# A change to a kernel

A Trainium2 kernel in Tile for eight cores. Each change is traced through the code before it is run; then its result is given, and at the end why.

## The inputs

From the reference program:

~~~python
kernel_name = 'mk_decoder_postln_d1_seqx_r4_a57417'
~~~

The reference program's inputs, by name, type and shape, before any split over the cores:

~~~text
x: bfloat16 [16, 256, 256]
ctx_1024: bfloat16 [16, 77, 256]
L0_attn_w_qkv: bfloat16 [768, 256]
L0_attn_w_out: bfloat16 [256, 256]
L0_attn_b_out: bfloat16 [256]
L0_xattn_Wq: bfloat16 [256, 256]
L0_xattn_bq: bfloat16 [256]
L0_xattn_Wk: bfloat16 [256, 256]
L0_xattn_bk: bfloat16 [256]
L0_xattn_Wv: bfloat16 [256, 256]
L0_xattn_bv: bfloat16 [256]
L0_ffn_ln1_weight: bfloat16 [256]
L0_ffn_ln1_bias: bfloat16 [256]
L0_ffn_ln2_weight: bfloat16 [256]
L0_ffn_ln2_bias: bfloat16 [256]
L0_ffn_qkv_weight: bfloat16 [384, 256]
L0_ffn_proj_weight: bfloat16 [256, 256]
L0_ffn_router_weight: bfloat16 [8, 256]
L0_ffn_moe_w1: bfloat16 [8, 256, 512]
L0_ffn_moe_w2: bfloat16 [8, 512, 256]
~~~

## The kernel

This version passes the check below.

~~~python
import numpy as np
import ml_dtypes
from concourse import mybir, bass
BF = mybir.dt.bfloat16
F32 = mybir.dt.float32
U32 = mybir.dt.uint32
AF = mybir.ActivationFunctionType
ALU = mybir.AluOpType
AX = mybir.AxisListType
EPS = 1e-5
ALL = [list(range(8))]
def input_shard_spec():
    b = ("core_a", "core_b", "hbm")
    return {"x": (b, None, None), "ctx_1024": (b, None, None)}
def _constants():
    p = np.arange(128)
    ident = np.eye(128)
    hmask = (p[:, None] // 16 == p[None, :] // 16).astype(np.float64)
    jt = np.arange(64) // 16
    kmask = np.where(p[:, None] < 64, 0.25, 1.0) * (p[:, None] // 16 % 4 == jt[None, :])
    seq = np.array([2 * (o % 8) + o // 8 for o in range(16)])
    neg = np.zeros((128, 128))
    neg[:16, :] = np.where(seq[:, None] > seq[p % 16][None, :], -1e30, 0.0)
    hot = np.zeros((128, 512))
    hot[:16, :] = np.arange(16)[:, None] == (np.arange(512)[None, :] % 16)
    cb = np.concatenate([hmask, kmask, neg, hot], 1).astype(ml_dtypes.bfloat16)
    eps = np.tile(np.array([[EPS, EPS * EPS, 1e-6, -1.0]]), (128, 1))
    iota = np.tile(np.arange(8)[None, :], (128, 1))
    cf = np.concatenate([eps, iota], 1).astype(np.float32)
    return ident.astype(ml_dtypes.bfloat16), cb, cf
def kernel(tc, ins, outs):
    nc = tc.nc
    out = outs[0]
    V, A, T, P, SP = nc.vector, nc.scalar, nc.tensor, nc.gpsimd, nc.sync
    id_np, cb_np, cf_np = _constants()
    id_d = nc.inline_tensor(id_np, name="id_tab")
    cb_d = nc.inline_tensor(cb_np, name="cb_tab")
    cf_d = nc.inline_tensor(cf_np, name="cf_tab")
    with (
        tc.sbuf_pool(name="sb", bufs=1) as sb,
        tc.sbuf_pool(name="wk", bufs=2) as wk,
        tc.psum_pool(name="ps", bufs=1) as pp,
    ):
        def psA(name, shape, dt=F32):
            return pp.tile(shape, dt, tag="A", bufs=3, name=name)
        def psH(name, shape, dt=F32):
            return pp.tile(shape, dt, tag="H", bufs=3, name=name)
        def psY(name, shape, dt=F32):
            return pp.tile(shape, dt, tag="Y", bufs=2, name=name)
        turn = [0]
        def psB(name, shape, dt=F32):
            turn[0] += 1
            return (psY if turn[0] % 5 in (2, 4) else psH)(name, shape, dt)
        t_in = sb.tile
        ident_t = t_in([128, 128], BF, name="ident")
        x_sb = t_in([128, 2, 2, 256], BF, name="x_sb")
        wkv = t_in([128, 4, 256], BF, name="wkv")
        wqq = t_in([128, 2, 256], BF, name="wqq")
        cb = t_in([128, 832], BF, name="cb")
        cf = t_in([128, 12], F32, name="cf")
        ctx = t_in([77, 2, 256], BF, name="ctx")
        wq = t_in([128, 2, 256], BF, name="wq")
        wkk = t_in([128, 2, 256], BF, name="wkk")
        wv = t_in([128, 2, 256], BF, name="wv")
        wo = t_in([128, 2, 256], BF, name="wo")
        vec = t_in([10, 128], BF, name="vec")
        brow = t_in([1, 2, 256], BF, name="brow")
        wf = t_in([128, 3, 256], BF, name="wf")
        wp = t_in([128, 2, 256], BF, name="wp")
        wr = t_in([8, 256], BF, name="wr")
        w1 = t_in([128, 8, 2, 512], BF, name="w1")
        w2 = t_in([128, 8, 4, 256], BF, name="w2")
        def rows(k):
            return ins[k].rearrange("(t p) c -> p t c", p=128)
        A.dma_start(out=ident_t[:], in_=id_d[:, :])
        SP.dma_start(out=x_sb[:, 0], in_=ins["x"][:, 0:128, :].rearrange("s p c -> p s c"))
        A.dma_start(out=wkv[:], in_=rows("L0_attn_w_qkv")[:, 2:6])
        SP.dma_start(out=x_sb[:, 1], in_=ins["x"][:, 128:256, :].rearrange("s p c -> p s c"))
        A.dma_start(out=wqq[:], in_=rows("L0_attn_w_qkv")[:, 0:2])
        SP.dma_start(out=cf[:], in_=cf_d[:, :])
        SP.dma_start(out=cb[:], in_=cb_d[:, :])
        SP.dma_start(out=wo[:], in_=rows("L0_attn_w_out"))
        SP.dma_start(out=wkk[:], in_=rows("L0_xattn_Wk"))
        SP.dma_start(out=wq[:], in_=rows("L0_xattn_Wq"))
        SP.dma_start(out=ctx[:], in_=ins["ctx_1024"].rearrange("s k c -> k s c"))
        P.dma_start(out=brow[:, 0, :], in_=ins["L0_attn_b_out"].rearrange("(o c) -> o c", o=1))
        for i, k in enumerate(["L0_xattn_bq", "L0_ffn_ln1_weight", "L0_ffn_ln1_bias", "L0_ffn_ln2_weight", "L0_ffn_ln2_bias"]):
            P.dma_start(out=vec[2 * i:2 * i + 2, :], in_=ins[k].rearrange("(t p) -> t p", p=128))
        P.dma_start(out=brow[:, 1, :], in_=ins["L0_xattn_bv"].rearrange("(o c) -> o c", o=1))
        SP.dma_start(out=wv[:], in_=rows("L0_xattn_Wv"))
        SP.dma_start(out=wf[:], in_=rows("L0_ffn_qkv_weight"))
        SP.dma_start(out=wp[:], in_=rows("L0_ffn_proj_weight"))
        SP.dma_start(out=wr[:], in_=ins["L0_ffn_router_weight"][:, :])
        for e in range(0, 8, 2):
            SP.dma_start(out=w1[:, e:e + 2], in_=ins["L0_ffn_moe_w1"][e:e + 2].rearrange("e (t p) f -> p e t f", p=128))
            SP.dma_start(out=w2[:, e:e + 2], in_=ins["L0_ffn_moe_w2"][e:e + 2].rearrange("e (t p) c -> p e t c", p=128))
        ident = ident_t[:]
        hmask = cb[:, 0:128]
        kmask = cb[:, 128:192]
        negm = cb[0:16, 192:320]
        hot = cb[0:16, 320:832]
        eps1 = cf[:, 0:1]
        eps2 = cf[:, 1:2]
        eps6 = cf[:, 2:3]
        neg1 = cf[:, 3:4]
        iota8 = cf[:, 4:12]
        A.preload_act_table_set("natural_log_exp_and_others")
        wz = t_in([128, 256], BF, name="wz")
        V.memset(wz[:], 0.5)
        onest = t_in([128, 512], BF, name="onest")
        V.memset(onest[:], 1.0)
        ones = onest[0:1, 0:128]
        mhalf = t_in([128, 8], F32, name="mhalf")
        P.memset(mhalf[:], -0.5)
        ebase = t_in([128, 8], F32, name="ebase")
        P.memset(ebase[:], float(np.e))
        identf_t = t_in([128, 128], F32, name="identf")
        P.tensor_copy(identf_t[:], ident)
        identf = identf_t[:]
        pw = psA("pw", [128, 256])
        for i in range(14):
            T.matmul(pw[:], wz[:, 0:128], wz[:], start=True, stop=True)
        nr = [t_in([128, 2, 256], BF, name=f"nr{h}") for h in range(2)]
        xr = [t_in([128, 2, 256], F32, name=f"xr{h}") for h in range(2)]
        every = [[t_in([128, 8, 256], BF, name=f"every{h}{s}") for s in range(2)] for h in range(2)]
        ev = [0]
        def evac(o, i):
            ev[0] ^= 1
            if ev[0]:
                V.tensor_copy(o, i)
            else:
                A.copy(o, i)
        with tc.collective(
            replica_groups=ALL,
            shared_outs=[t[:] for t in (*nr, *xr, *every[0], *every[1])],
            sems=9,
        ) as cc:
            xT = t_in([128, 2, 512], BF, name="xT")
            for h in range(2):
                pt = psA("pt", [128, 2, 256], BF)
                for s in range(2):
                    for kt in range(2):
                        T.transpose(pt[:, kt, s * 128:(s + 1) * 128], x_sb[:, h, s, kt * 128:(kt + 1) * 128], ident)
                evac(xT[:, :, h * 256:(h + 1) * 256], pt[:])
            wkvT = t_in([128, 2, 512], BF, name="wkvT")
            for kt in range(2):
                pt = psB("ptw", [128, 512], BF)
                for o in range(4):
                    T.transpose(pt[:, o * 128:(o + 1) * 128], wkv[:, o, kt * 128:(kt + 1) * 128], ident)
                evac(wkvT[:, kt, :], pt[:])
            wqT = t_in([128, 2, 256], BF, name="wqT")
            pt = psB("ptw", [128, 2, 256], BF)
            for kt in range(2):
                for o in range(2):
                    T.transpose(pt[:, kt, o * 128:(o + 1) * 128], wqq[:, o, kt * 128:(kt + 1) * 128], ident)
            evac(wqT[:], pt[:])
            def elu1(dst, src):
                e = wk.tile([128, 512], BF, name="elu_e", tag="elu_e")
                A.activation(e[:], src, AF.Exp, bias=neg1)
                V.scalar_tensor_tensor(dst, e[:], 1.0, src, ALU.min, ALU.max)
            k_sb = [t_in([128, 2, 256], BF, name=f"k_sb{h}") for h in range(2)]
            v_sb = [t_in([128, 2, 256], BF, name=f"v_sb{h}") for h in range(2)]
            qT = t_in([128, 2, 512], BF, name="qT")
            for h in range(2):
                pk = psB("pk", [128, 512])
                T.matmul(pk[:], ones, onest[0:1, :], start=True, stop=False, skip_group_check=True)
                for s in range(2):
                    t = (2 * h + s) * 128
                    for kt in range(2):
                        T.matmul(pk[:, s * 256:(s + 1) * 256], xT[:, kt, t:t + 128], wkvT[:, kt, 0:256], start=False, stop=kt == 1, skip_group_check=True)
                elu1(k_sb[h][:].rearrange("p s c -> p (s c)"), pk[:])
            for h in range(2):
                pvv = psA("pvv", [128, 2, 256])
                for s in range(2):
                    t = (2 * h + s) * 128
                    for kt in range(2):
                        T.matmul(pvv[:, s, :], xT[:, kt, t:t + 128], wkvT[:, kt, 256:512], start=kt == 0, stop=kt == 1)
                evac(v_sb[h][:], pvv[:])
            for h in range(2):
                pq = psB("pq", [128, 2, 256])
                T.matmul(pq[:].rearrange("p a t -> p (a t)"), ones, onest[0:1, :], start=True, stop=False, skip_group_check=True)
                for hh in range(2):
                    for kt in range(2):
                        T.matmul(pq[:, hh, :], wqT[:, kt, hh * 128:(hh + 1) * 128], xT[:, kt, h * 256:(h + 1) * 256], start=False, stop=kt == 1, skip_group_check=True)
                elu1(qT[:, h], pq[:].rearrange("p a t -> p (a t)"))
            pks = psA("pks", [128, 4, 128])
            pkv = psA("pkv", [128, 4, 128])
            for dst, rhs in ((pks, None), (pkv, v_sb)):
                for s in range(2):
                    for hh in range(2):
                        c = slice(hh * 128, (hh + 1) * 128)
                        for h in range(2):
                            r = onest[:, 0:128] if rhs is None else rhs[h][:, s, c]
                            T.matmul(dst[:, 2 * s + hh, :], k_sb[h][:, s, c], r, start=h == 0, stop=h == 1)
            ksm = t_in([128, 4, 128], BF, name="ksm")
            kvm = t_in([128, 4, 128], BF, name="kvm")
            V.tensor_tensor(ksm[:], pks[:], hmask.unsqueeze(1).to_broadcast([128, 4, 128]), ALU.mult)
            V.tensor_tensor(kvm[:], pkv[:], hmask.unsqueeze(1).to_broadcast([128, 4, 128]), ALU.mult)
            oT = t_in([128, 2, 2, 256], BF, name="oT")
            def linear(h, ps):
                pd = ps("pd", [128, 2, 2, 128])
                pn = ps("pn", [128, 2, 2, 128])
                for i, (dst, m) in enumerate(((pd, ksm), (pn, kvm))):
                    for hh in range(2):
                        for s in range(2):
                            t = (2 * hh + s) * 128
                            T.matmul(dst[:, hh, s, :], m[:, 2 * s + hh, :], qT[:, h, t:t + 128], start=True, stop=True)
                    if i == 0:
                        yield
                yield
                z = wk.tile([128, 512], F32, name="z", tag="z")
                A.activation(z[:], pd[:].rearrange("p a s t -> p (a s t)"), AF.Ln, bias=eps6)
                A.activation(z[:], z[:], AF.Exp, scale=-1.0)
                yield
                V.tensor_tensor(oT[:, h].rearrange("p a t -> p (a t)"), pn[:].rearrange("p a s t -> p (a s t)"), z[:], ALU.mult)
            woT = t_in([128, 2, 256], BF, name="woT")
            wvT = t_in([128, 2, 256], BF, name="wvT")
            def transposed(src, dst, ps):
                pt = ps("ptw", [128, 2, 256], BF)
                for kt in range(2):
                    for o in range(2):
                        T.transpose(pt[:, kt, o * 128:(o + 1) * 128], src[:, o, kt * 128:(kt + 1) * 128], ident)
                A.copy(dst[:], pt[:])
            ctxT = t_in([128, 2, 154], BF, name="ctxT")
            vT = t_in([128, 10], F32, name="vT")
            vTb = t_in([128, 10], BF, name="vTb")
            mth = t_in([128, 2, 256], BF, name="mth")
            mtl = t_in([128, 2, 256], BF, name="mtl")
            vvh = t_in([128, 2], BF, name="vvh")
            vvl = t_in([128, 2], BF, name="vvl")
            gh = t_in([128, 2, 154], BF, name="gh")
            gl = t_in([128, 2, 154], BF, name="gl")
            vrh = t_in([1, 154], BF, name="vrh")
            vrl = t_in([1, 154], BF, name="vrl")
            def key_prep():
                transposed(wo, woT, psY)
                pt = psH("ptw", [128, 2, 2, 78], BF)
                for kt in range(2):
                    for s in range(2):
                        T.transpose(pt[:, kt, s, 0:77], ctx[:, s, kt * 128:(kt + 1) * 128], ident[0:77, 0:77])
                V.tensor_copy(ctxT[:].rearrange("p a (s k) -> p a s k", s=2), pt[:, :, :, 0:77])
                pt = psH("ptw", [128, 10], BF)
                T.transpose(pt[:], vec[:, :], ident[0:10, 0:10])
                V.tensor_copy(vTb[:], pt[:])
                V.tensor_copy(vT[:], pt[:])
                yield
                pm = psH("pm", [128, 2, 256])
                for ct in range(2):
                    for d in range(2):
                        T.matmul(pm[:, ct, :], wkk[:, d, ct * 128:(ct + 1) * 128], wq[:, d, :], start=d == 0, stop=d == 1)
                yield
                A.copy(mth[:], pm[:])
                yield
                V.tensor_tensor(mtl[:], pm[:], mth[:], ALU.subtract)
                yield
                puv = psH("puv", [128, 2])
                for ct in range(2):
                    for d in range(2):
                        T.matmul(puv[:, ct:ct + 1], wkk[:, d, ct * 128:(ct + 1) * 128], vTb[:, d:d + 1], start=d == 0, stop=d == 1)
                pg = psH("pg", [128, 2, 154])
                for ct in range(2):
                    n = 0
                    for w in (mth, mtl):
                        for c2 in range(2):
                            T.matmul(pg[:, ct, :], w[:, c2, ct * 128:(ct + 1) * 128], ctxT[:, c2, :], start=n == 0, stop=n == 3)
                            n += 1
                yield
                V.tensor_copy(vvh[:], puv[:])
                V.tensor_tensor(vvl[:], puv[:], vvh[:], ALU.subtract)
                yield
                A.copy(gh[:], pg[:])
                yield
                V.tensor_tensor(gl[:], pg[:], gh[:], ALU.subtract)
                yield
                pr = psH("pr", [1, 154])
                n = 0
                for w in (vvh, vvl):
                    for c2 in range(2):
                        T.matmul(pr[:], w[:, c2:c2 + 1], ctxT[:, c2, :], start=n == 0, stop=n == 3)
                        n += 1
                yield
                A.copy(vrh[:], pr[:])
                V.tensor_tensor(vrl[:], pr[:], vrh[:], ALU.subtract)
            def moments(srcs, nm):
                n = len(srcs)
                st = wk.tile([128, n, 6], F32, name="st" + nm, tag="st", bufs=4)
                mv = wk.tile([128, n, 2], F32, name="mv" + nm, tag="mv", bufs=6)
                for i, src in enumerate(srcs):
                    V.bn_stats(st[:, i, :], src)
                for i in range(n):
                    V.bn_aggr(mv[:, i, :], st[:, i, :])
                return mv
            def neg_mr(mv, r, nm):
                nb = wk.tile([128, 2, 1], F32, name="nb" + nm, tag="nb", bufs=4)
                V.scalar_tensor_tensor(nb[:], mv[:, :, 0:1], -1.0, r, ALU.mult, ALU.mult)
                return nb
            x2f = t_in([128, 2, 2, 256], F32, name="x2f")
            ns = [t_in([128, 2, 256], BF, name=f"ns{h}") for h in range(2)]
            xs = [t_in([128, 2, 256], F32, name=f"xs{h}") for h in range(2)]
            vh = t_in([77, 2, 256], BF, name="vh")
            vl = t_in([77, 2, 256], BF, name="vl")
            def value_prep():
                transposed(wv, wvT, psH)
                yield
                pv = psY("pv", [77, 2, 256])
                for s in range(2):
                    for c2 in range(2):
                        T.matmul(pv[:, s, :], ctxT[:, c2, s * 77:(s + 1) * 77], wvT[:, c2, :], start=c2 == 0, stop=False)
                    T.matmul(pv[:, s, :], onest[0:1, 0:77], brow[:, 1, :], start=False, stop=True)
                A.copy(vh[:], pv[:])
                yield
                V.tensor_tensor(vl[:], pv[:], vh[:], ALU.subtract)
            def send(h):
                cc.remote_dma_broadcast_einops(nr[h][:], ns[h][:], remote_sem=cc.sems[2 * h], rearrange="R (b S) t c -> S (R b) t c")
                cc.remote_dma_broadcast_einops(xr[h][:], xs[h][:], remote_sem=cc.sems[2 * h + 1], rearrange="R (b S) t c -> S (R b) t c")
                cc.wait_inc(cc.sems[2 * h], 16, acquire=[nr[h][:]])
                cc.wait_inc(cc.sems[2 * h + 1], 16, acquire=[xr[h][:]])
            def stage2(h, ps):
                py = [ps("py", [128, 256]) for s in range(2)]
                for s in range(2):
                    T.matmul(py[s][:], ident, x_sb[:, h, s, :], start=True, stop=False)
                    T.matmul(py[s][:], ones, brow[:, 0, :], start=False, stop=False)
                    for hh in range(2):
                        T.matmul(py[s][:], oT[:, h, hh, s * 128:(s + 1) * 128], woT[:, hh, :], start=False, stop=hh == 1)
                yield
                mv = moments([py[0][:], py[1][:]], "1")
                yield
                r = wk.tile([128, 2, 1], F32, name="r1", tag="r1")
                A.activation(r[:], mv[:, :, 1:2], AF.Ln, bias=eps1)
                A.activation(r[:], r[:], AF.Exp, scale=-0.5)
                yield
                nb = neg_mr(mv, r[:], "1")
                yield
                V.tensor_scalar(x2f[:, h, 0, :], py[0][:], mv[:, 0, 0:1], r[:, 0], ALU.subtract, ALU.mult)
                A.activation(x2f[:, h, 1, :], py[1][:], AF.Identity, bias=nb[:, 1], scale=r[:, 1])
                yield
                px = ps("px", [128, 2, 2, 128])
                for s in range(2):
                    for kt in range(2):
                        T.transpose(px[:, s, kt, :], x2f[:, h, s, kt * 128:(kt + 1) * 128], identf)
                yield
                xh = wk.tile([128, 2, 2, 128], BF, name="xh", tag="xh")
                xl = wk.tile([128, 2, 2, 128], BF, name="xl", tag="xl")
                A.copy(xh[:], px[:])
                yield
                V.tensor_tensor(xl[:], px[:], xh[:], ALU.subtract)
                yield
                pc = ps("pc", [128, 2, 80])
                for s in range(2):
                    k = slice(s * 77, (s + 1) * 77)
                    for a, g in ((xh, gh), (xh, gl)):
                        for kt in range(2):
                            T.matmul(pc[:, s, 0:77], a[:, s, kt, :], g[:, kt, k], start=g is gh and kt == 0, stop=False)
                    T.matmul(pc[:, s, 0:77], ones, vrh[:, k], start=False, stop=False)
                    T.matmul(pc[:, s, 0:77], ones, vrl[:, k], start=False, stop=False)
                    for kt in range(2):
                        T.matmul(pc[:, s, 0:77], xl[:, s, kt, :], gh[:, kt, k], start=False, stop=kt == 1)
                yield
                nmx = wk.tile([128, 2], F32, name="nmx", tag="nmx")
                V.tensor_reduce(nmx[:], pc[:, :, 0:77], AX.X, ALU.max, negate=True)
                yield
                pe = wk.tile([128, 2, 77], BF, name="pe", tag="pe")
                sm = wk.tile([128, 2], F32, name="sm", tag="sm")
                for s in range(2):
                    A.activation(pe[:, s, :], pc[:, s, 0:77], AF.Exp, bias=nmx[:, s:s + 1], accum_out=sm[:, s:s + 1])
                yield
                rs = wk.tile([128, 2], F32, name="rsm", tag="rsm")
                V.reciprocal(rs[:], sm[:])
                yield
                ppt = ps("ppt", [77, 2, 128], BF)
                for s in range(2):
                    T.transpose(ppt[:, s, :], pe[:, s, :], ident)
                yield
                pT = wk.tile([77, 2, 128], BF, name="pT", tag="pT")
                V.tensor_copy(pT[:], ppt[:])
                yield
                po = ps("po", [128, 2, 256])
                for s in range(2):
                    T.matmul(po[:, s, :], pT[:, s, :], vh[:, s, :], start=True, stop=False)
                    T.matmul(po[:, s, :], pT[:, s, :], vl[:, s, :], start=False, stop=True)
                yield
                y2 = wk.tile([128, 2, 256], F32, name="y2", tag="y2")
                for s in range(2):
                    V.scalar_tensor_tensor(y2[:, s, :], po[:, s, :], rs[:, s:s + 1], x2f[:, h, s, :], ALU.mult, ALU.add)
                yield
                mv = moments([y2[:, 0, :], y2[:, 1, :]], "2")
                yield
                r = wk.tile([128, 4, 1], F32, name="r2", tag="r2")
                A.activation(r[:, 0:2], mv[:, :, 1:2], AF.Ln, bias=eps1)
                A.activation(r[:, 2:4], mv[:, :, 1:2], AF.Ln, bias=eps2, scale=1.0 + EPS)
                A.activation(r[:], r[:], AF.Exp, scale=-0.5)
                yield
                for s in range(2):
                    V.tensor_scalar(ns[h][:, s, :], y2[:, s, :], mv[:, s, 0:1], r[:, 2 + s], ALU.subtract, ALU.mult)
                for s in range(2):
                    P.tensor_scalar(xs[h][:, s, :], y2[:, s, :], mv[:, s, 0:1], r[:, s], ALU.subtract, ALU.mult)
                yield
                send(h)
            wqf = t_in([128, 2, 256], BF, name="wqf")
            wkvp = t_in([128, 2, 576], BF, name="wkvp")
            wpp = t_in([128, 2, 256], BF, name="wpp")
            wpT = t_in([64, 4, 256], BF, name="wpT")
            wrT = t_in([128, 2, 8], F32, name="wrT")
            def third_prep():
                for kt in range(2):
                    pt = psY("ptw", [128, 384], BF)
                    for o in range(3):
                        T.transpose(pt[:, o * 128:(o + 1) * 128], wf[:, o, kt * 128:(kt + 1) * 128], ident)
                    for ih in range(2):
                        A.mul(
                            wqf[:, kt, ih * 128:(ih + 1) * 128].rearrange("p (i j d) -> p i j d", i=2, j=4),
                            pt[:, 0:256].rearrange("p (j ih i d) -> p ih i j d", j=4, ih=2, i=2)[:, ih],
                            0.25,
                        )
                    diag = wkvp[:, kt, :].rearrange("p (j x) -> p j x", x=144)[:, :, 0:128].rearrange("p j (a y) -> p j a y", a=2)[:, :, :, 0:16]
                    A.copy(diag, pt[:, 256:384].rearrange("p (a j d) -> p j a d", a=2, j=4))
                    if kt:
                        yield
                pt = psY("ptw", [64, 4, 256], BF)
                for i in range(4):
                    for o in range(2):
                        T.transpose(pt[:, i, o * 128:(o + 1) * 128], wpp[:, o, i * 64:(i + 1) * 64], ident)
                A.copy(wpT[:], pt[:])
                yield
                pt = psY("ptw", [128, 2, 8], BF)
                for kt in range(2):
                    T.transpose(pt[:, kt, :], wr[:, kt * 128:(kt + 1) * 128], ident[0:8, 0:8])
                V.tensor_copy(wrT[:], pt[:])
            P.memset(wkvp[:], 0.0)
            for o in range(2):
                P.tensor_copy(wpp[:, o, :].rearrange("p (i j d) -> p j i d", i=4, j=4), wp[:, o, :].rearrange("p (j i d) -> p j i d", j=4, i=4))
            l2T = [t_in([128, 2, 256], BF, name=f"l2T{h}") for h in range(2)]
            acc = [t_in([128, 2, 256], F32, name=f"acc{h}") for h in range(2)]
            gw = [t_in([128, 2, 8], F32, name=f"gw{h}") for h in range(2)]
            def pow_rstd(mv, nm):
                n = mv.shape[1]
                ve = wk.tile([128, n, 1], F32, name="ve" + nm, tag="ve" + nm)
                r = wk.tile([128, n, 1], F32, name="r" + nm, tag="r" + nm)
                V.tensor_scalar(ve[:], mv[:, :, 1:2], EPS, None, ALU.add)
                P.tensor_tensor(r[:], ve[:], mhalf[:, 0:n].unsqueeze(2), ALU.pow)
                return r
            def act_rstd(mv, nm):
                r = wk.tile([128, 1, 1], F32, name="ra" + nm, tag="ra" + nm)
                A.activation(r[:], mv[:, :, 1:2], AF.Ln, bias=eps1)
                A.activation(r[:], r[:], AF.Exp, scale=-0.5)
                return r
            def attn(h):
                p1 = psH if h else psA
                tT = wk.tile([128, 2, 256], BF, name="tT", tag="tT")
                pts = []
                for kt in range(2):
                    pt = p1("pnt", [128, 256], BF)
                    for sl in range(2):
                        T.transpose(pt[:, sl * 128:(sl + 1) * 128], nr[h][:, sl, kt * 128:(kt + 1) * 128], ident)
                    pts.append(pt)
                yield
                for kt in range(2):
                    o = tT[:, kt, :].rearrange("p (b l r) -> p l r b", b=16, l=2)
                    i = pts[kt][:].rearrange("p (l r b) -> p l r b", l=2, r=8)
                    w, b = vT[:, 2 + kt:3 + kt], vT[:, 4 + kt:5 + kt]
                    if kt or h:
                        A.activation(o, i, AF.Identity, bias=b, scale=w)
                    else:
                        V.tensor_scalar(o, i, w, b, ALU.mult, ALU.add)
                yield
                pk = [p1("pk3", [128, 2, 256]) for u in range(2)]
                pq = [psY("pq3", [128, 2, 128]) for u in range(2)]
                for u in range(2):
                    for ih in range(2):
                        for kt in range(2):
                            T.matmul(pq[u][:, ih, :], wqf[:, kt, ih * 128:(ih + 1) * 128], tT[:, kt, u * 128:(u + 1) * 128], start=kt == 0, stop=kt == 1)
                for j in range(4):
                    for kt in range(2):
                        T.matmul(pk[j // 2][:, j % 2, :], wkvp[:, kt, j * 128:(j + 1) * 128], tT[:, kt, :], start=kt == 0, stop=kt == 1)
                yield
                q3 = wk.tile([64, 16, 2, 2, 16], BF, name="q3", tag="q3")
                for u in range(2):
                    for il in range(2):
                        o = q3[:, 8 * u:8 * u + 8, :, il, :].rearrange("p b a s -> p a b s")
                        i = pq[u][64 * il:64 * il + 64].rearrange("p a (b s) -> p a b s", b=8)
                        A.copy(o, i)
                yield
                kv = wk.tile([128, 16, 4, 16], BF, name="kv", tag="kv")
                for u in range(2):
                    o = kv[:, :, 2 * u:2 * u + 2, :].rearrange("p b j t -> p j b t")
                    i = pk[u][:].rearrange("p j (b t) -> p j b t", b=16)
                    if u or h:
                        A.copy(o, i)
                    else:
                        V.tensor_copy(o, i)
                yield
                pS = p1("pS", [128, 512])
                T.matmul(pS[:], negm, hot, start=True, stop=False, skip_group_check=True)
                for b in range(16):
                    lhs = q3[:, b].rearrange("p a l s -> p (a l s)")
                    pb = 64 * (b // 2 % 2)
                    cg = 64 * (b // 4 * 2 + b % 2)
                    T.matmul(pS[pb:pb + 64, cg:cg + 64], lhs, kv[0:64, b].rearrange("p j t -> p (j t)"), start=False, stop=True, skip_group_check=True)
                yield
                pV = psY("pV", [128, 8, 64], BF)
                for g in range(8):
                    T.transpose(pV[:, g, :], kv[64:128, 2 * g:2 * g + 2].rearrange("p b j t -> p (b j t)"), ident[64:128, 64:128])
                vb = wk.tile([128, 8, 64], BF, name="vb", tag="vb")
                A.copy(vb[:], pV[:])
                yield
                S3 = pS[:].rearrange("p (g t) -> p g t", t=16)
                mx = wk.tile([128, 32], F32, name="mx", tag="mx")
                V.tensor_reduce(mx[:], S3, AX.X, ALU.max)
                yield
                sd = wk.tile([128, 512], F32, name="sd", tag="sd")
                V.tensor_tensor(sd[:].rearrange("p (g t) -> p g t", t=16), S3, mx[:].unsqueeze(2).to_broadcast([128, 32, 16]), ALU.subtract)
                yield
                se = wk.tile([128, 512], BF, name="se", tag="se")
                se3 = se[:].rearrange("p (g t) -> p g t", t=16)
                A.activation(se[:], sd[:], AF.Exp)
                yield
                ssum = wk.tile([128, 32], F32, name="ssum", tag="ssum")
                V.tensor_reduce(ssum[:], se3, AX.X, ALU.add)
                V.reciprocal(ssum[:], ssum[:])
                yield
                pb3 = wk.tile([128, 512], BF, name="pb3", tag="pb3")
                V.tensor_tensor(pb3[:].rearrange("p (g t) -> p g t", t=16), se3, ssum[:].unsqueeze(2).to_broadcast([128, 32, 16]), ALU.mult)
                yield
                pT3 = wk.tile([128, 512], BF, name="pT3", tag="pT3")
                for u in range(2):
                    pP = psA("pP", [128, 256], BF)
                    for g in range(2):
                        c = (2 * u + g) * 128
                        T.transpose(pP[:, g * 128:(g + 1) * 128], pb3[:, c:c + 128], ident)
                    if u:
                        A.copy(pT3[:, 256:512], pP[:])
                    else:
                        V.tensor_copy(pT3[:, 0:256], pP[:])
                yield
                aT = wk.tile([64, 4, 16, 16], BF, name="aT", tag="aT")
                for r in range(2):
                    pO = psA("pO", [64, 8, 64])
                    rr = slice(64 * r, 64 * r + 64)
                    for g in range(8):
                        T.matmul(pO[:, g, :], vb[rr, g, :], pT3[rr, g * 64:(g + 1) * 64], start=True, stop=True)
                    src = pO[:].rearrange("p g (i s) -> p i s g", i=4)
                    dst = aT[:].rearrange("p i s (g r) -> p r i s g", r=2)[:, r]
                    if r:
                        A.copy(dst, src)
                    else:
                        V.tensor_copy(dst, src)
                yield
                mvs, rr2, n2s, l2fs, pls, hids = [], [], [], [], [], []
                pfs = [psA("pf", [128, 256]) for sl in range(2)]
                for sl in range(2):
                    for i in range(4):
                        lhs = aT[:, i, sl * 8:(sl + 1) * 8, :].rearrange("p s b -> p (s b)")
                        T.matmul(pfs[sl][:], lhs, wpT[:, i, :], start=i == 0, stop=i == 3)
                def hidden(sl):
                    hid = wk.tile([128, 256], F32, name="hid", tag="hid", bufs=3)
                    V.tensor_tensor(hid[:], pfs[sl][:], xr[h][:, sl, :], ALU.add)
                    hids.append(hid)
                def stats(sl):
                    mv = moments([hids[sl][:]], "3")
                    rr2.append(pow_rstd(mv, "3") if h or sl else act_rstd(mv, "3"))
                    P.tensor_tensor(acc[h][:, sl, :], hids[sl][:], xr[h][:, sl, :], ALU.add)
                    mvs.append(mv)
                def normed(sl):
                    n2 = wk.tile([128, 256], F32, name="n2", tag="n2")
                    V.tensor_scalar(n2[:], hids[sl][:], mvs[sl][:, 0, 0:1], rr2[sl][:, 0], ALU.subtract, ALU.mult)
                    pl = [psA("pl", [128, 128]) for kt in range(2)]
                    for kt in range(2):
                        T.transpose(pl[kt][:], n2[:, kt * 128:(kt + 1) * 128], identf)
                    return pl
                hidden(0)
                stats(0)
                yield
                hidden(1)
                yield
                for sl in range(2):
                    pl = normed(sl)
                    yield
                    if sl == 0:
                        stats(1)
                        yield
                    c = slice(sl * 128, (sl + 1) * 128)
                    l2f = wk.tile([128, 2, 128], F32, name="l2f", tag="l2f")
                    for kt in range(2):
                        w, b = vT[:, 6 + kt:7 + kt], vT[:, 8 + kt:9 + kt]
                        if kt:
                            A.activation(l2T[h][:, kt, c], pl[kt][:], AF.Identity, bias=b, scale=w)
                        else:
                            V.tensor_scalar(l2T[h][:, kt, c], pl[kt][:], w, b, ALU.mult, ALU.add)
                    yield
                    for kt in range(2):
                        w, b = vT[:, 6 + kt:7 + kt], vT[:, 8 + kt:9 + kt]
                        V.tensor_scalar(l2f[:, kt, :], pl[kt][:], w, b, ALU.mult, ALU.add)
                    yield
                    pr = psA("prr", [128, 8])
                    for kt in range(2):
                        T.matmul(pr[:], l2f[:, kt, :], wrT[:, kt, :], start=kt == 0, stop=kt == 1)
                    lg = wk.tile([128, 8], F32, name="lg", tag="lg")
                    V.tensor_copy(lg[:], pr[:])
                    m8 = wk.tile([128, 8], F32, name="m8", tag="m8")
                    i8 = wk.tile([128, 8], U32, name="i8", tag="i8")
                    V.max_with_indices(m8[:], i8[:], lg[:])
                    yield
                    ge = wk.tile([128, 8], F32, name="ge", tag="ge")
                    gd = wk.tile([128, 8], F32, name="gd", tag="gd")
                    gs = wk.tile([128, 1], F32, name="gs", tag="gs")
                    V.tensor_scalar(ge[:], m8[:], m8[:, 0:1], None, ALU.subtract)
                    A.activation(ge[:], ge[:], AF.Tanh, scale=0.5)
                    V.tensor_scalar(gd[:], ge[:], -1.0, 1.0, ALU.mult, ALU.add)
                    V.reciprocal(gd[:], gd[:])
                    V.scalar_tensor_tensor(ge[:], ge[:], 1.0, gd[:], ALU.add, ALU.mult)
                    V.tensor_reduce(gs[:], ge[:], AX.X, ALU.add)
                    V.reciprocal(gs[:], gs[:])
                    f2 = wk.tile([128, 2], F32, name="f2", tag="f2")
                    V.tensor_copy(f2[:], i8[:, 0:2])
                    V.tensor_scalar(ge[:, 0:2], ge[:, 0:2], gs[:], None, ALU.mult)
                    g1 = wk.tile([128, 8], F32, name="g1", tag="g1")
                    V.tensor_scalar(g1[:], iota8, f2[:, 0:1], ge[:, 0:1], ALU.is_equal, ALU.mult)
                    V.tensor_scalar(gw[h][:, sl, :], iota8, f2[:, 1:2], ge[:, 1:2], ALU.is_equal, ALU.mult)
                    V.tensor_tensor(gw[h][:, sl, :], gw[h][:, sl, :], g1[:], ALU.add)
                    yield
            def moe_up(h, sl, e):
                c = slice(sl * 128, (sl + 1) * 128)
                ph = psH("ph", [128, 4, 128])
                for ft in range(4):
                    for kt in range(2):
                        T.matmul(ph[:, ft, :], w1[:, e, kt, ft * 128:(ft + 1) * 128], l2T[h][:, kt, c], start=kt == 0, stop=kt == 1)
                hs = wk.tile([128, 4, 128], BF, name="hs", tag="hs", bufs=7)
                A.activation(hs[:], ph[:], AF.Gelu_apprx_tanh)
                return hs
            def moe_down(h, sl, e, hs, spare=False):
                py = (psH if spare else psY)("pyy", [128, 256])
                for ft in range(4):
                    T.matmul(py[:], hs[:, ft, :], w2[:, e, ft, :], start=ft == 0, stop=ft == 3)
                V.scalar_tensor_tensor(acc[h][:, sl, :], py[:], gw[h][:, sl, e:e + 1], acc[h][:, sl, :], ALU.mult, ALU.add)
            def finish(h, sl):
                fo = t_in([128, 256], BF, name=f"fo{h}{sl}")
                mv = moments([acc[h][:, sl, :]], "4")
                last = h == 1 and sl == 1
                r = act_rstd(mv, "4") if last else pow_rstd(mv, "4")
                V.tensor_scalar(fo[:], acc[h][:, sl, :], mv[:, 0, 0:1], r[:, 0], ALU.subtract, ALU.mult)
                ev_t = every[h][sl]
                k = 4 + 2 * h + sl
                view = out.rearrange("(R l) (q b r) c -> l q R b (r c)", l=2, q=2, r=8)[sl, h]
                parts = [(slice(0, 64), cc.sems[k], SP), (slice(64, 128), cc.sems[8], A)] if last else [(slice(0, 128), cc.sems[k], SP)]
                for c, sem, _ in parts:
                    cc.remote_dma_broadcast_einops(ev_t[c], fo[c], remote_sem=sem, repeat="R p c -> S p R c")
                for c, sem, eng in parts:
                    cc.wait_inc(sem, 16, acquire=[ev_t[c]])
                    eng.dma_start(out=view[c.start // 16:c.stop // 16], in_=ev_t[c].rearrange("p r c -> p (r c)"))
            warm = []
            def fill(n, src=None):
                for i in range(n):
                    T.matmul(warm[-1][:], wz[:, 0:128], (wz[:] if src is None else src), start=True, stop=True)
            E = mybir.EngineType
            L, G = attn(0), attn(1)
            F, S = stage2(0, psA), stage2(1, psH)
            K, W, X = key_prep(), value_prep(), third_prep()
            n0, n1 = linear(0, psA), linear(1, psY)
            def go(*gs):
                for g in gs:
                    next(g, None)
            def lead(n=1):
                go(*[L] * n)
            def lag(n=1):
                go(*[G] * n)
            units = [(h, sl, e) for h in range(2) for sl in range(2) for e in range(8)]
            with tc.manual_schedule(engines={E.PE, E.Activation, E.DVE}):
                go(K, n0, K, n0, n0)
                go(n1, n0, K)
                go(n1, W, n1)
                go(F, K, K, W)
                go(F, F, K)
                go(F, F, n1)
                go(K, K)
                go(W)
                go(F, K, S, F, F, K)
                go(F, S)
                warm.append(psY("pwe", [128, 256]))
                fill(4)
                go(F, F, S, S)
                go(F, F, F)
                fill(2)
                go(S)
                go(F, F)
                go(S, X, F)
                go(S, F, S)
                go(F, F)
                go(S, X, X)
                warm.append(psH("pwf", [128, 256]))
                fill(2)
                go(S, S, S)
                fill(2, ns[0][:, 1, :])
                go(L, L)
                go(S, S, X)
                go(L, L)
                go(S, S, S, S)
                go(L)
                go(S, S)
                go(L, L, L)
                fill(5)
                go(L, G, L, G)
                fill(5)
                go(L, G, L, G)
                fill(2)
                go(L, G)
                fill(2)
                go(L)
                fill(2)
                go(L)
                A.preload_act_table_set("gelu_apprx_tanh_and_others")
                fill(8)
                go(L, L)
                fill(2)
                go(L, L)
                live = [(units[0], moe_up(*units[0]))]
                live.append((units[1], moe_up(*units[1])))
            with tc.manual_schedule(engines={E.PE}):
                with tc.high_priority(offset=300):
                    lead(2)
                live.append((units[2], moe_up(*units[2])))
                with tc.high_priority(offset=300):
                    lead(2)
                live.append((units[3], moe_up(*units[3])))
                plan = [3, 1, 1, 1, 0, 1, 1, 1, 1, 2, 1] + [1] * 30
                def step(i, u):
                    if u is not None:
                        live.append((u, moe_up(*u)))
                        if u == units[-1]:
                            A.preload_act_table_set("natural_log_exp_and_others")
                    lead(1)
                    (h, sl, e), hs = live.pop(0)
                    moe_down(h, sl, e, hs, u is None and e in (5, 7))
                    if e == 7:
                        finish(h, sl)
                    lag(plan[i])
                for i, u in enumerate(units[4:-1]):
                    step(i, u)
            with tc.manual_schedule(engines={E.PE, E.Activation}):
                for i, u in enumerate([units[-1]] + [None] * 4):
                    step(27 + i, u)
~~~

## The check

Each version is built for the chip and then run in the instruction-level simulator with its race detector on. The run must end, and the outputs must be finite and agree with the reference within bounds. A version can fail by a data race, a semaphore race, a deadlock, NaN or inf, wrong values, a read of memory that it has not written, or a refusal by the build. The simulator fills memory that was never written with NaN and refuses most reads of bytes that still belong to an earlier tile. Tile gives a tile its slot at its first write; tiles of one tag take their slots in the order in which the code first writes them, while other ready work may be reordered; a deadlock over slots is found when the kernel is built.

## Change 1, to the kernel above

~~~diff
--- before.py
+++ after.py
@@ -281,6 +281,7 @@
                 yield
                 A.copy(vrh[:], pr[:])
                 V.tensor_tensor(vrl[:], pr[:], vrh[:], ALU.subtract)
+            warm = []
             def moments(srcs, nm):
                 n = len(srcs)
                 st = wk.tile([128, n, 6], F32, name="st" + nm, tag="st", bufs=4)
@@ -307,6 +308,7 @@
                     for c2 in range(2):
                         T.matmul(pv[:, s, :], ctxT[:, c2, s * 77:(s + 1) * 77], wvT[:, c2, :], start=c2 == 0, stop=False)
                     T.matmul(pv[:, s, :], onest[0:1, 0:77], brow[:, 1, :], start=False, stop=True)
+                yield
                 A.copy(vh[:], pv[:])
                 yield
                 V.tensor_tensor(vl[:], pv[:], vh[:], ALU.subtract)
@@ -320,6 +322,10 @@
                 for s in range(2):
                     T.matmul(py[s][:], ident, x_sb[:, h, s, :], start=True, stop=False)
                     T.matmul(py[s][:], ones, brow[:, 0, :], start=False, stop=False)
+                if h == 0:
+                    warm.append(psY("pwe", [128, 256]))
+                    fill(1)
+                for s in range(2):
                     for hh in range(2):
                         T.matmul(py[s][:], oT[:, h, hh, s * 128:(s + 1) * 128], woT[:, hh, :], start=False, stop=hh == 1)
                 yield
@@ -647,7 +653,6 @@
                 for c, sem, eng in parts:
                     cc.wait_inc(sem, 16, acquire=[ev_t[c]])
                     eng.dma_start(out=view[c.start // 16:c.stop // 16], in_=ev_t[c].rearrange("p r c -> p (r c)"))
-            warm = []
             def fill(n, src=None):
                 for i in range(n):
                     T.matmul(warm[-1][:], wz[:, 0:128], (wz[:] if src is None else src), start=True, stop=True)
@@ -670,48 +675,47 @@
                 go(n1, W, n1)
                 go(F, K, K, W)
                 go(F, F, K)
+                fill(4)
                 go(F, F, n1)
                 go(K, K)
-                go(W)
-                go(F, K, S, F, F, K)
+                go(F, W, W, K, F, F, K)
+                fill(3)
                 go(F, S)
-                warm.append(psY("pwe", [128, 256]))
-                fill(4)
-                go(F, F, S, S)
-                go(F, F, F)
+                go(F, F, X, X, S)
+                go(F, F, F, S, S)
                 fill(2)
-                go(S)
-                go(F, F)
+                go(F, S, F)
                 go(S, X, F)
                 go(S, F, S)
-                go(F, F)
-                go(S, X, X)
+                go(S, F, F)
                 warm.append(psH("pwf", [128, 256]))
+                go(S, S, X)
+                fill(6)
+                go(L, L)
+                go(S, S, S)
                 fill(2)
-                go(S, S, S)
-                fill(2, ns[0][:, 1, :])
+                go(L, L, L)
+                go(S, S)
+                fill(2)
+                go(L, L, L, L)
+                go(S)
+                fill(4)
+                go(L, S)
+                fill(8)
+                go(L, S, S)
+                fill(6)
                 go(L, L)
-                go(S, S, X)
-                go(L, L)
-                go(S, S, S, S)
-                go(L)
-                go(S, S)
-                go(L, L, L)
-                fill(5)
-                go(L, G, L, G)
-                fill(5)
-                go(L, G, L, G)
                 fill(2)
                 go(L, G)
-                fill(2)
-                go(L)
-                fill(2)
-                go(L)
+                fill(3)
+                go(L, G)
                 A.preload_act_table_set("gelu_apprx_tanh_and_others")
-                fill(8)
+                fill(3)
+                go(G)
                 go(L, L)
                 fill(2)
                 go(L, L)
+                go(G)
                 live = [(units[0], moe_up(*units[0]))]
                 live.append((units[1], moe_up(*units[1])))
             with tc.manual_schedule(engines={E.PE}):
@@ -721,7 +725,7 @@
                 with tc.high_priority(offset=300):
                     lead(2)
                 live.append((units[3], moe_up(*units[3])))
-                plan = [3, 1, 1, 1, 0, 1, 1, 1, 1, 2, 1] + [1] * 30
+                plan = [1, 2, 1, 1, 1, 0, 1, 1, 1, 2, 1, 1] + [1] * 30
                 def step(i, u):
                     if u is not None:
                         live.append((u, moe_up(*u)))
~~~

### Trace

1. The hunks, in order.
 - `warm = []` moves above `moments`; a Python list only.
 - `value_prep` gains a `yield` between the `pv` matmuls (tag Y) and `A.copy(vh[:], pv[:])`, so W has four segments instead of three.
 - `stage2` splits the `py` loop; for `h == 0` it allocates `pwe` (tag Y) and issues `fill(1)` between the two halves.
 - The later `warm = []` is removed.
 - The `go`/`fill` list is rewritten: F, K, W, S, X, L and G interleave differently.
 - `plan` becomes `[1, 2, 1, 1, 1, 0, 1, 1, 1, 2, 1, 1] + [1] * 30`, which sets how often G advances per step.

2. Names. `fill` is defined after `stage2`, but the generator body runs only at the first `next(F)`, inside the manual schedule, by which time `fill` and `warm` exist. `warm[-1]` is `pwe` from F1 until `pwf` is appended. `fill(4)` follows F1. The operand `wz` is memset at the top. This closes.

3. The interrupted accumulation. `py[s]` is left open with `stop=False` while `fill(1)` runs `start=True` on `pwe`. Does that clear the bits of `py`? The Trainium skill's PSUM page limits the clearing to the bank and quadrants written. `py` has tag A and `pwe` tag Y, so the live tiles occupy different banks. The sums survive.

4. Tag Y slots (`bufs=2`). First-write order: K1 `ptw`, n1 `pd`, n1 `pn`, `pwe` in F1, `pv` in W2, X's tiles, `pq3`. `pd` is last read in n1 segment 3, before F1, so `pwe` gets that slot. `pn` is read in n1 segment 4, which is traced after W2. Is there a cycle? PE waits at `pv` for the DVE multiply in n1-4. DVE work ahead of it is K4, F2, K6, F4 and F5; these need `py` from F1, `puv` from K5, and ACT's F3, all issued on PE before W2. So n1-4 can run and frees `pn`. `pv` is then freed by W4's subtract. X1 and X2 cycle through that one slot while `pwe` lives until the `fill(2)` before F15. No cycle.

5. Tag H slots (`bufs=3`). S1 holds two `py` until S5. `pwf` is written after S9 and takes one slot; S13 `ppt` and S15 `po` use the others. G1 takes two `pnt`, freed by G2; G3 takes two `pk3` beside `pwf`. The last fill precedes L18, so the `ph` of the first `moe_up` takes the slot of `pwf`, and Gelu frees it each time. `pk3` is freed in G5 at step 0. This closes too.

6. Early data order. W2 reads `ctxT` (K1) and `wvT` (W1). F9 reads `gh` (K7), `gl` (K8), `vrh` and `vrl` (K10). F15 reads `vh` (W3) and `vl` (W4). S1 reads `oT[:, 1]`, written by n1-4. X1, X2 and X3 all run before L3, L15 and L21, which read `wqf`/`wkvp`, `wpT` and `wrT`; the extra X in `go(S, S, X)` is exhausted and harmless. F20 sends before L1 reads `nr[0]`; S20 runs before G1 reads `nr[1]`.

7. `attn` segments, by yields: 1 `pnt`, 2 `tT`, 3 `pk3`/`pq3`, 4 `q3`, 5 `kv`, 6 `pS`, 7 `vb`, 8 `mx`, 9 `sd`, 10 `se`, 11 `ssum`, 12 `pb3`, 13 `pT3`, 14 `aT`, 15 `pf` with `stats(0)`, 16 `hidden(1)`, 17 `normed(0)`, 18 `stats(1)`, 19 `l2T` for sl=0, 20 `l2f`, 21 router, 22 `gw`; then 23 `normed(1)`, 24 `l2T` for sl=1, 25 `l2f`, 26 router, 27 `gw`.

8. L. The new list calls L 2+3+4+1+1+2+1+1+2+2 = 19 times before `moe_up(*units[0])`, which reads `l2T[0]` sl=0 written in segment 19. The passing list also gives 19. The two `lead(2)` reach L23; steps 0 to 3 run L24 to L27. Unit 8, at step 4, reads sl=1 from L24. L closes.

9. G. The new list calls G in `go(L, G)` twice and `go(G)` twice: G1 to G4. After that only `lag(plan[i])` advances it, and it comes last in `step`. Running totals: i=0 5, i=1 7, i=2 8, i=3 9, i=4 10, i=5 10, i=6 11, i=7 12, i=8 13, i=9 15, i=10 16, i=11 17.

10. Who reads `l2T[1]` first? `enumerate(units[4:-1])` hands units[16] = (1, 0, 0) to step 12. `live.append((u, moe_up(*u)))` runs before that step's lag, so only G17 has been traced. Its matmul reads `l2T[h][:, kt, c]` with h=1, c = 0:128. The writers are the `A.activation(l2T[h][:, kt, c], ...)` and `V.tensor_scalar(l2T[h][:, kt, c], ...)` of G19, traced by the lag of step 13. No earlier line writes `l2T[1]`: it is a fresh `t_in` tile with no memset.

11. Check of the count against the passing version: G is called 5 times early, and its plan entries 0 to 11 sum to 3+1+1+1+0+1+1+1+1+2+1+1 = 14, giving 19 before step 12. That meets segment 19 exactly. The new total is 4+13 = 17, two segments short, so the disagreement is real.

12. Can the scheduler repair it? Dependencies follow accesses as traced: a read traced before any write has no producer, and the later G19 write is only ordered after that read. PE is under `manual_schedule`, so the matmul also stays before G17's transposes. Step 13's `moe_up(1, 0, 1)` also precedes G19.

13. Remaining places. `moe_down` of unit 16 at step 16 reads `gw[1]` sl=0 after G21, while G22 writes it: a second read too early. Unit 24 at step 20 reads sl=1 after G24 (step 18), and `gw[1]` sl=1 is written by G27 in step 21, before step 24. `acc[1]` sl=0 comes from G15 at step 9. Those close.

14. Weighing. The slot changes hold and the semaphores are unaltered. The unwritten read of `l2T[1]` at step 12 is certain on every schedule, with the read of `gw[1]` behind it. The expected failure is a read of never-written memory, whether reported when the tile without a slot is read or when the simulator meets its bytes; NaN further on would only be a consequence.

Verdict before the run: it reads memory that it has not written, or goes out of bounds (chance of passing: 3 in 100).

### Result

The version read memory that it had not written, or went out of bounds.

~~~text
concourse.bass_interp.WorkerFailure: Worker process crashed during simulation: 1 (exit code 1), 2 (exit code 1), 3 (exit code 1), 4 (exit code 1), 5 (exit code 1), 6 (exit code 1), 7 (exit code 1), 8 (exit code 1)
Worker 1 raised RuntimeError: Attempt to read data for sbuf tensor l2T1_326 (id: 78) accessed memory that's uninitialized
(The other workers' errors are in this exception's `raised`, and on stderr.)
~~~

## Trying a fix

Step 10 found this fault: `l2T1` in the message is `l2T[1]`, the stationary operand of `moe_up(1, 0, 0)` at step 12. Only 4 early calls plus 13 in `plan` precede it, against the 19 segments needed. Two more calls must come before step 12. Raising entry 0 from 1 to 3 restores the passing totals from step 5 on.

~~~diff
--- before.py
+++ after.py
@@ -726,5 +726,5 @@
                     lead(2)
                 live.append((units[3], moe_up(*units[3])))
-                plan = [1, 2, 1, 1, 1, 0, 1, 1, 1, 2, 1, 1] + [1] * 30
+                plan = [3, 2, 1, 1, 1, 0, 1, 1, 1, 2, 1, 1] + [1] * 30
                 def step(i, u):
                     if u is not None:
~~~

The running totals become 7, 9, 10, 11, 12, 12, 13, 14, 15, 17, 18, 19, so G19 precedes unit 16. G22 falls at step 14 before its `moe_down`, G24 at step 16 and G27 at step 19, before unit 24 needs them. The new risk is slots: G5 to G7 share step 0, where `pS` and `pV` follow `pk3` and `pq3`. The passing kernel traced G6 to G8 there, so this risk is small. Chance of passing: 90 in 100.

The patched version passed the check.

The patch cures the fault: the run ends clean on the patched `plan`, though it was not run on a chip. The cause calls `l2T[1]` the stationary operand; in `T.matmul(ph[:, ft, :], w1[...], l2T[h][:, kt, c], ...)` that is `w1`, and `l2T` is the moving operand. Given up is the change's later pace of G in steps 0 to 11. Raising entries 10 and 11 to 2 would also reach 19, untested.

## Why change 1 failed

Deciding rule: dependencies follow the order in which accesses are traced, so a read traced before its writer has no producer, and the later write only comes after it. Before the change the calls of G reached the writing segment in the lag just before the read, with none to spare.

A chip would be harmed (not run): units 16 and 17 would multiply whatever bytes SBUF held in `l2T[1]`.

The trace in hindsight. The verdict before the run was right. Steps 9 to 11 decided it, and their counts hold.

Step 12 is false in one place: "the matmul also stays before G17's transposes". G17 is traced in the lag of step 11, so those transposes precede the matmul; the missing segments 18 and 19 issue nothing on PE. The conclusion stands, because the missing writes are ACT and DVE work traced later.

Step 4 is loose where it counts "ACT's F3" among what is "all issued on PE before W2". F3 is ACT work traced after W2. It needs only the moments of F2, which need `py` from F1, so it waits on no PE work behind `pv`, and the closure holds.

Step 13's second early read, of `gw[1]` at step 16, recounts correctly; no run reported it, and the patched version, with G22 at step 14, does not have it. The patched version passes with the rest of the change unaltered, which agrees with the slot closures of steps 4 and 5.

To carry over. When a change alters how many advances of a generator are traced before a consumer, in an explicit list or in a `plan`, recount the total of advances before the first read of each tile that the generator writes and compare it with the segment that writes that tile, remembering whether the advance stands before or after the read in the step.
